# A change to a kernel

A Trainium2 kernel in raw Bass. Each change is traced through the code before it is run; then its result is given, and at the end why.

## The inputs

The reference program's inputs, by name, type and shape:

~~~text
x: float32 [64, 32, 512]
itok_B_3_7: int32 [64]
itok_B_2_6: int32 [64]
L0_cond_weight: float32 [8, 512, 512]
L0_ffn_gate: float32 [8, 16]
L0_ffn_kernel: float32 [512, 512]
L0_ffn_bias: float32 [512]
L0_ffn_lora_A: float32 [16, 32, 512]
L0_ffn_lora_B: float32 [16, 512, 32]
L0_ffn_lora_A_shared: float32 [32, 512]
L0_ffn_lora_B_shared: float32 [512, 32]
L1_cond_W_gate: float32 [1376, 512]
L1_cond_W_up: float32 [1376, 512]
L1_cond_W_down: float32 [512, 1376]
L1_cond_A_gate: float32 [1, 16, 16, 512]
L1_cond_B_gate: float32 [1, 16, 1376, 16]
L1_cond_A_up: float32 [1, 16, 16, 512]
L1_cond_B_up: float32 [1, 16, 1376, 16]
L1_cond_A_down: float32 [1, 16, 16, 1376]
L1_cond_B_down: float32 [1, 16, 512, 16]
L1_ffn_W: float32 [512, 512]
L1_ffn_b: float32 [512]
L1_ffn_A: float32 [64, 512]
L1_ffn_B: float32 [512, 64]
L1_ffn_gate_w: float32 [4, 512]
L1_ffn_gate_b: float32 [4]
~~~

## The kernel

This version passes the check below. Parts that the changes do not touch are left out, as marked.

~~~python
from contextlib import ExitStack
import numpy as np
import concourse.bass as bass
from concourse import mybir
F32 = mybir.dt.float32
F32R = mybir.dt.float32r
I32 = mybir.dt.int32
U32 = mybir.dt.uint32
ACT = mybir.ActivationFunctionType
ALU = mybir.AluOpType
AX = mybir.AxisListType
P = 128
# ... lines 13 to 21 left out
F = 1376
NF = -(-F // P)
N_ADP, RANK1 = 16, 16
GI = P // RANK1
GT = GI * ITEM_T
RANKS = (8, 16, 32, 64)
RMAX = RANKS[-1]
NR = len(RANKS)
RS = RMAX + NR
LINKS = 9 + NR
TB = 512
NTB = TOKENS // TB
NGT = TB // GT
# ... lines 35 to 44 left out
HALF = P // 2
FAR = 1000.0
CONST_W = {
    "adapter_no": N_ADP, "adapter_eighth": N_COND, "before": ITEMS, "ones": P, "fours": ITEMS // BI,
    "slot_no": SLOTS, "delta": RANK0, "item_no": P, "dummy": SLOTS, "quadrant": BI, "row_in_item": 1, "ident": P,
    "own_group": GROUPS, "heads": ITEMS,
    "group_mask": TB, "bin_end": NBIN, "half_slot": ITEMS, "own_row": NBIN, "fill_row": NBIN, "slot_of_row": 1,
    "chunk_row": NF, "fix_row": 2,
# ... lines 53 to 60 left out
def constants():
# ... lines 62 to 67 left out
    put("ident", np.eye(P))
# ... lines 69 to 83 left out
    slot = p % HALF // RANK1
# ... lines 85 to 90 left out
    put("chunk_row", np.arange(NF)[None] * N_ADP * RANK1 + p % RANK1)
    put("fix_row", np.concatenate([3 * (p % RANK1) + p // HALF, 3 * (p % RANK1) + 2], 1))
    return c
def two_layers(nc, a, out):
    with ExitStack() as ctx:
        base = -(-nc.sbuf_base // 64) * 64
        top = {"at": base}
        def sb(name, shape, dt, at=None):
            size = 4 * int(np.prod(shape[1:]))
            if at is None:
                at = top["at"]
                top["at"] = at + -(-size // 32) * 32
            return nc.alloc_sbuf_tensor_at(name, list(shape), dt, offset=at)
# ... lines 104 to 133 left out
        h0_at = top["at"]
        h0 = sb("h0", [P, RING, D], F32)
        tok1 = sb("tok1", [P, SUB, D], F32, at=h0_at)
        bd_hi, bd_lo = pair("bd", [P, NGT, D], at=h0_at)
        s1_at = top["at"]
        ra_raw = sb("ra_raw", [P, C, RS], F32)
        ra_lo = sb("ra_lo", [P, C, RS], F32R, at=s1_at)
# ... lines 141 to 147 stand in the diff
        cand = sb("cand", [P, NBIN, N_ADP], F32, at=s1_at + 8 * NBIN * N_ADP)
        at_b = {"at": s1_at}
        def small(name, shape, dt=F32):
            size = 4 * int(np.prod(shape[1:]))
            at = at_b["at"]
            at_b["at"] = at + -(-size // 32) * 32
            assert at_b["at"] <= s1_at + 4 * (C * RS + D)
# ... lines 155 to 191 left out
        idx_s = sb("idx_s", [P, NBLK], U32)
# ... lines 193 to 269 left out
        fix_a = sb("fix_a", [P, NGT, D], F32)
        fix_b = sb("fix_b", [P, NGT, D], F32)
        tg_hi, tg_lo = pair("tg", [P, 2, TB])
        assert top["at"] <= w_at
        top["at"] = w_at
        gu_at = top["at"]
        gu_hi, gu_lo = pair("gu", [P, 2, 2 * D])
        htb_hi, htb_lo = pair("htb", [P, C, TB], at=gu_at)
        at_hi, at_lo = pair("at", [P, NGT, D])
        assert top["at"] == w_at + 3 * slot_bytes
        gu_raw = sb("gu_raw", [P, 2 * D], F32)
# ... lines 281 to 286 stand in the diff
        tm = sb("tm", [P, 2, TB], F32)
        mexp = sb("mexp", [P, SUB, RMAX], F32, at=tm_at)
        td_at = top["at"]
        td_hi, td_lo = pair("td", [P, TB])
        r64_hi, r64_lo = pair("r64", [P, TB], at=td_at)
        ra_hi = sb("ra_hi", [P, C, RS], F32R)
        rb = sb("rb", [2 * RMAX, D], F32R)
# ... lines 294 to 299 left out
        psX = psum("psX", [P, TB])
        H0_BANK = (psX, psT, psG, psU)
        A_BANK = (psG, psU)
        HT0 = ((ht0_hi, ht0_lo), (ht1_hi, ht1_lo))
        HT2 = ((hta_hi, hta_lo), (htb_hi, htb_lo))
        TOK = (tok0, tok1)
        def cst(name, rows=P):
            return const[0:rows, CONST_AT[name]:CONST_AT[name] + CONST_W[name]]
        def sixteen(rows=P):
# ... lines 309 to 314 stand in the diff
            ids1_f sel1_ps onehot1_s count1_ps perm1_s pos1_ps item1_ready mask1_ready idx_tab_ready x_all_in
            gsel_f sh_hi_s g_hi_s la_hi_s la_lo_s lb_hi_s lb_lo_s sh_lo_s g_lo_s
            kern_ps kfold_s kern_f kern_hi kern_lo aeff_ps beff_ps aeff_done beff_even beff_odd
            w_hi_s w_lo_s xs_hi xs_lo c_ps c_out0 c_out1 c_st0 c_st1 c_st2 c_st3
# ... lines 319 to 325 stand in the diff
        S = {n: sem(n) for n in names}
        block = ctx.enter_context(nc.Block())
        def value(eng, count):
            return count if isinstance(count, int) else eng.to_reg(count)
        def alone(eng):
            eng.wait_ge(S["const_in"], 16)
        def last(fc, before=0):
            return isinstance(fc, int) and fc == NF - 1 - before
        def chunks(eng, body, head, tail):
            rounds = (NF - head - tail) // UNROLL
            for fc in range(head):
                body(fc, fc // 2, fc % 2)
            with eng.Fori(0, rounds) as i:
                for k in range(head, head + UNROLL):
                    body(UNROLL * i + k, UNROLL // 2 * i + k // 2, k % 2)
            for fc in range(head + UNROLL * rounds, NF):
                body(fc, fc // 2, fc % 2)
# ... lines 343 to 362 left out
        def ae_of(t):
            return a_eff[:, :, t * R2:t * R2 + R2].unsqueeze(2).broadcast_to([P, C, 2, R2])
        def doubled(ae):
            return ae[:].rearrange("p c (k n) -> p c k n", k=2)
        def tokens_of(t):
            return slice(t * TB, t * TB + TB)
        @block.sync
        def _(sp):
# ... lines 371 to 376 left out
            def load_w(k):
                e = sp.value_load(w_order[0:1, k:k + 1], min_val=0, max_val=N_COND - 1)
                sp.dma_start(w_raw[:, k, :], a["cond_w"][bass.ds(e, 1), :, :].rearrange("e p n -> (e p) n")
# ... lines 380 to 404 left out
            def load_gu(fc, n):
                sp.wait_ge(S["gu_hi_s"], n)
                sp.wait_ge(S["gu_lo_s"], n)
                sp.dma_start(gu_raw[:], a["gu"][bass.ds(fc, 1), :, :].rearrange("f p n -> (f p) n")
                             ).then_inc(S["gu_in"], 16)
            load_h0(0)
            load_h0(1)
            load_gu(0, 0)
            load_h0(2)
# ... lines 414 to 420 stand in the diff
                sp.dma_start(rb_raw[0:RMAX], a["rb"]).then_inc(S["late_in"], 16)
                sp.dma_start(rb_raw[RMAX:2 * RMAX], a["rb"]).then_inc(S["late_in"], 16)
            def body(t):
                def load(fc, j, par):
                    n = NF * t + fc
                    if not last(fc):
                        load_gu(fc + 1, n + 1)
                    sp.wait_ge(S["dn_hi_s"], n)
                    sp.wait_ge(S["dn_lo_s"], n)
                    sp.dma_start(dn_raw[:], a["dn"][bass.ds(fc, 1), :, :].rearrange("f p n -> (f p) n")
                                 ).then_inc(S["dn_in"], 16)
                chunks(sp, load, 2, 1)
                if t < NTB - 1:
                    load_gu(0, NF * t + NF)
# ... lines 435 to 444 left out
        def _(pool):
            def low(dst, x, hi, s):
                pool.tensor_tensor(dst, x, hi, ALU.subtract).then_inc(s, 1)
            def scatter(b):
                ring = b % RING
                pool.indirect_dma_start(h0_dram, bass.IndirectOffsetOnAxis(idx_s[:, b:b + 1], 0), h0[:, ring, :], None
                                        ).then_inc(S[f"c_st{ring}"], 16)
            pool.wait_ge(S["idx_ready"], 1)
            for b in range(NBLK):
# ... lines 454 to 460 stand in the diff
                pool.wait_ge(S["bd_lo_s"], t)
                for k, dst in enumerate((fix_a, fix_b)):
                    for g in range(NGT):
# ... lines 464 to 509 stand in the diff
                body(t)
        @block.scalar
        def _(act):
            def high(dst, x, s):
                act.activation(dst, x, ACT.Copy).then_inc(s, 1)
            act.dma_start(ids1[:], a["ids1"]).then_inc(S["ids1_in"], 16)
            act.wait_ge(S["shared_in"], 16)
            high(sh_hi[:], sh[:], S["sh_hi_s"])
# ... lines 518 to 522 left out
            def high_w(e):
                act.wait_ge(S[f"w_in{e}"], 16)
                high(w_hi[:, e, :], w_raw[:, e, :], S["w_hi_s"])
            def high_xs(b, at=None):
# ... lines 527 to 529 left out
                for j in range(BI):
                    high(xs_hi[:, b % AHEAD, :, j, :], x_all[:, :, bass.ds(at[j], ITEM_T)], S["xs_hi"])
# ... lines 532 to 544 left out
            for c in range(C):
                high(w_hi[:, 0, c * D:c * D + D], w_raw[:, 0, c * D:c * D + D], S["w_hi_s"])
            high_xs(2)
            high_w(1)
            for b in range(NBLK):
# ... lines 550 to 555 left out
                if b == NBLK - AHEAD:
                    act.wait_ge(S["lora_a_in"], 16)
                    multiplied(act, 16)
                    high(la_hi[:], lora_a[:], S["la_hi_s"])
            act.wait_ge(S["gsel_f"], 1)
            high(g_hi[:], gsel[:], S["g_hi_s"])
            multiplied(act)
            act.wait_ge(S["lora_b_in"], 16)
            high(lb_hi[:], lora_b[:], S["lb_hi_s"])
# ... lines 565 to 570 left out
            high(doubled(ae_hi), ae_of(0), S["ae_s"])
            high(k_hi[:], kraw[:], S["kern_hi"])
# ... lines 573 to 576 left out
            high(be[0:R2], b_eff[:, 0, :], S["be_s"])
            def high_h0(t):
                for c in range(C):
                    act.wait_ge(S["h0t_ps"], C * t + c + 1)
                    high(HT0[t % 2][0][:, c, :], H0_BANK[c][:], S["h0t_hi"])
            def high_gu(par, n, free):
                act.wait_ge(S["gu_in"], 16 * (n + 1))
                act.wait_ge(S["up_ps"], free)
                high(gu_hi[:, par, :], gu_raw[:], S["gu_hi_s"])
            def high_bu(par, gathers):
                act.wait_ge(S[f"ab_in{par}"], 16 * NGT * gathers)
                high(bu[:, par], ab[:, par, :, P:STAB], S["bu_hi_s"])
            def high_at(t):
                for g in range(NGT):
                    act.wait_ge(S["at_ps"], NGT * t + g + 1)
                    high(at_hi[:, g, :], A_BANK[g][:], S["at_hi_s"])
            high_h0(0)
            for t in range(NTB):
                act.wait_ge(S["t0_m"], t + 1)
                high(r64_hi[:], r64_a[:], S["t0_hi"])
                if t < NTB - 1:
                    act.wait_ge(S["t0_ps"], t + 1)
                    high(doubled(ae_hi), ae_of(t + 1), S["ae_s"])
# ... lines 600 to 603 left out
                    high(be[0:R2], b_eff[:, t + 1, :], S["be_s"])
            def high_x1(t, at):
                act.wait_ge(S["x1_f"], C * NTB)
                act.wait_ge(S["up_ps"], NF * t)
                for j, col in enumerate(at):
                    i = j * ITEM_T
                    high(x1_hi[:, :, i:i + ITEM_T], x_all[:, :, bass.ds(col, ITEM_T)], S["x1_hi_s"])
            def high_tg(t, k):
                act.wait_ge(S["tg_m"], 4 * t + 2 * k + 2)
                high(tg_hi[:, k, :], tm[:, k, :], S["tg_hi_s"])
            def put_h(t, at):
                act.wait_ge(S["h_ps"], C * t + 2)
                for j, col in enumerate(at):
                    i = j * ITEM_T
                    act.activation(h_all[:, 0:2, bass.ds(col, ITEM_T)], psD[:, 0:2, i:i + ITEM_T], ACT.Copy
# ... lines 619 to 629 left out
            def body(t):
                taken, placed = [], []
                def step(fc, j, par):
                    n = NF * t + fc
                    first = isinstance(fc, int) and fc == 0
                    if not first and not last(fc):
                        high_gu(1 - par, n + 1, n)
# ... lines 637 to 643 stand in the diff
                        taken.extend(block_cols(act, t + 1))
                    if last(fc):
                        placed.extend(block_cols(act, t))
                    act.wait_ge(S["gate_ps"], n + 1)
                    act.wait_ge(S["act_f_s"], n)
                    act.activation(silu[:], psG[:], ACT.Silu).then_inc(S["silu_s"], 1)
                    act.wait_ge(S["act_f_s"], n + 1)
                    high(act_hi[:, par, :], act_f[:], S["act_hi_s"])
                    if first:
                        act.wait_ge(S["fix_in"], 64 * (t + 1))
                        act.wait_ge(S["h_ps"], C * t)
                        high(bd_hi[:], fix_b[:], S["bd_hi_s"])
                    if first and t == 2:
                        act.wait_ge(S["late_in"], 64)
                        high(wf_hi[:], wf_raw[:], S["wf_hi_s"])
                        high(ra_hi[:], ra_raw[:], S["wf_hi_s"])
                        high(rb[:], rb_raw[:], S["wf_hi_s"])
                chunks(act, step, 1, 1)
# ... lines 662 to 665 left out
                high(td_hi[:], tm[:, 1, :], S["td_hi_s"])
                if t < NTB - 1:
                    high_gu(0, NF * t + NF, NF * t + NF)
                    high_bu(0, (NF // 2 + 1) * (t + 1) + 1)
                    high_tg(t + 1, 0)
                    high_tg(t + 1, 1)
                    high_gu(1, NF * t + NF + 1, NF * t + NF)
                    high_bu(1, NF // 2 * (t + 1) + 1)
# ... lines 674 to 676 left out
            def high_h(t):
                act.wait_ge(S["lin_ps"], max(t - 1, 0))
                for c in range(C):
                    high(HT2[t % 2][0][:, c, :], h_all[:, c, tokens_of(t)], S["h_hi_s"])
# ... lines 681 to 684 left out
            for t in range(NTB):
                act.wait_ge(S["r_ps"], t + 1)
                act.activation(scores[RMAX:RS, :], psX[RMAX:RS, :], ACT.Identity,
                               bias=bias[RMAX:RS, 2 * C:2 * C + 1]).then_inc(S["r_sb"], 1)
                act.activation(scores[0:RMAX, :], psX[0:RMAX, :], ACT.Copy).then_inc(S["r_sb"], 1)
# ... lines 690 to 692 left out
                high(r64_hi[:], r64[:], S["xa_hi"])
# ... lines 694 to 696 left out
        def _(dve):
            def low(dst, x, hi, s):
                dve.tensor_tensor(dst, x, hi, ALU.subtract).then_inc(s, 1)
# ... lines 700 to 711 left out
            low(sh_lo[:], sh[:], sh_hi[:], S["sh_lo_s"])
# ... lines 713 to 719 left out
            then(dve.tensor_tensor(over[:], psX[0:ITEMS, N_COND:2 * N_COND].unsqueeze(2)
                                   .broadcast_to([ITEMS, N_COND, ITEMS // BI]),
                                   cst("fours", ITEMS).unsqueeze(1).broadcast_to([ITEMS, N_COND, ITEMS // BI]),
                                   ALU.is_gt))
            then(dve.tensor_reduce(nblk[:], over[:], AX.X, ALU.add))
            then(dve.scalar_tensor_tensor(out=key[:], in0=nblk[:], scalar=-1.0, in1=cst("adapter_eighth", ITEMS),
                                          op0=ALU.mult, op1=ALU.add))
            then(dve.tensor_tensor(ahead[:], key[:].unsqueeze(1).broadcast_to(square),
                                   key[:].unsqueeze(2).broadcast_to(square), ALU.is_lt))
            both(dve.tensor_tensor(earlier[:], nblk[:].unsqueeze(1).broadcast_to(square), ahead[:], ALU.mult),
                 dve.tensor_reduce(w_slot[:], ahead[:], AX.X, ALU.add))
            square[0] = 1
            both(dve.tensor_reduce(start[:], earlier[:], AX.X, ALU.add),
                 dve.tensor_tensor(at_slot[:], w_slot[0:1].unsqueeze(1).broadcast_to(square),
                                   cst("adapter_no", 1)[:, 0:N_COND].unsqueeze(2).broadcast_to(square), ALU.is_equal))
            both(dve.scalar_tensor_tensor(out=place[:], in0=start[:], scalar=float(BI), in1=psX[0:ITEMS, 0:N_COND],
                                          op0=ALU.mult, op1=ALU.add),
                 dve.tensor_tensor(order_n[:], at_slot[:],
                                   cst("adapter_no", 1)[:, 0:N_COND].unsqueeze(1).broadcast_to(square), ALU.mult))
            both(dve.tensor_tensor(own[:], place[:], onehot[:], ALU.mult),
# ... lines 740 to 743 left out
            then(dve.scalar_tensor_tensor(out=own_w[:], in0=w_slot[:], scalar=float(1 - N_COND), in1=onehot[:],
                                          op0=ALU.add, op1=ALU.mult))
            dve.tensor_reduce(item_w[:], own_w[:], AX.X, ALU.add).then_inc(S["item_w_s"], 1)
            dve.wait_ge(S["sel1_ps"], 1)
            then(dve.tensor_tensor(sel1[:], psU[0:ITEMS, 2 * N_ADP:2 * N_ADP + GROUPS], cst("own_group", ITEMS), ALU.mult))
# ... lines 749 to 752 left out
            dve.tensor_scalar(item_at[:], psT[0:1, 0:SLOTS], float(ITEM_T), None, ALU.mult).then_inc(S["item_ready"], 1)
# ... lines 754 to 761 left out
            def count_bins():
                then(dve.tensor_tensor(tri[:], cst("adapter_no").unsqueeze(1).broadcast_to(across),
                                       cst("adapter_no").unsqueeze(2).broadcast_to(across), ALU.is_le))
# ... lines 765 to 767 left out
                for k in range(2):
                    then(dve.tensor_tensor(pre[:, k], miss[:, k].unsqueeze(1).broadcast_to(across), tri[:], ALU.mult))
                then(dve.tensor_reduce(upto[:], pre[:], AX.X, ALU.add))
            def fill_bins():
                both(dve.tensor_tensor(below[:], upto[:], miss[:], ALU.subtract),
                     dve.tensor_tensor(far[:], upto[:, 0].unsqueeze(1).broadcast_to(across),
                                       upto[:, 1].unsqueeze(2).broadcast_to(across), ALU.is_lt))
                then(dve.scalar_tensor_tensor(out=cand[:], in0=far[:], scalar=FAR,
                                              in1=upto[:, 0].unsqueeze(1).broadcast_to(across),
                                              op0=ALU.mult, op1=ALU.add))
                both(dve.tensor_reduce(least[:], cand[:], AX.X, ALU.min),
                     dve.tensor_tensor(step_z[:], upto[:, 1], below[:, 0], ALU.subtract))
                both(dve.tensor_tensor(short[:], least[:], upto[:, 1], ALU.subtract),
                     dve.scalar_tensor_tensor(out=step_h[:], in0=miss[:, 1], scalar=0.0, in1=step_z[:],
                                              op0=ALU.is_gt, op1=ALU.mult))
                both(dve.scalar_tensor_tensor(out=short_h[:], in0=miss[:, 1], scalar=0.0, in1=short[:],
                                              op0=ALU.is_gt, op1=ALU.mult),
                     dve.tensor_tensor(from_z[:], below[:, 0], step_h[:], ALU.add))
                then(dve.tensor_tensor(room[:], miss[:, 0], short_h[:], ALU.add))
            def find_fillers():
                then(dve.tensor_tensor(far[:], upto[:, 1].unsqueeze(1).broadcast_to(across),
                                       from_z[:].unsqueeze(2).broadcast_to(across), ALU.is_le))
                both(dve.tensor_tensor(cand[:], far[:], upto[:, 1].unsqueeze(1).broadcast_to(across), ALU.mult),
# ... lines 791 to 795 left out
            def rank_items():
                then(dve.tensor_tensor(qm[:], rank1[:], room[0:ITEMS], ALU.add))
                then(dve.tensor_tensor(qo[:], qm[:], onehot1[:], ALU.mult))
# ... lines 799 to 801 left out
            def place_fillers():
                then(dve.scalar_tensor_tensor(out=past[:], in0=first4[0:ITEMS], scalar=rank_m[:], in1=fills[:],
                                              op0=ALU.is_le, op1=ALU.mult))
                both(dve.scalar_tensor_tensor(out=hit[:], in0=end4[0:ITEMS], scalar=rank_m[:], in1=past[:],
                                              op0=ALU.is_gt, op1=ALU.mult),
                     dve.tensor_tensor(moved[:], cst("bin_end", ITEMS), end4[0:ITEMS], ALU.subtract))
                both(dve.tensor_tensor(hit_at[:], hit[:], moved[:], ALU.mult),
                     dve.scalar_tensor_tensor(out=own_at[:], in0=room[0:ITEMS], scalar=float(BI),
                                              in1=cst("bin_end", ITEMS), op0=ALU.add, op1=ALU.subtract))
                then(dve.tensor_tensor(own_in[:], own_at[:], onehot1[:], ALU.mult))
            def place_items():
                then(dve.scalar_tensor_tensor(out=there[:], in0=own_in[:], scalar=is_own[:], in1=hit_at[:],
                                              op0=ALU.mult, op1=ALU.subtract))
                both(dve.tensor_reduce(less[:], there[:], AX.X, ALU.add),
                     dve.tensor_scalar(is_fill[:], is_own[:], -1.0, 1.0, ALU.mult, ALU.add))
# ... lines 817 to 819 left out
                dve.tensor_scalar(perm1_f[:], perm1[:], is_fill[:], None, ALU.mult).then_inc(S["perm1_s"], 1)
            def item_places():
                dve.wait_ge(S["pos1_ps"], 1)
                dve.tensor_scalar(item1_at[:], psX[0:1, 0:ITEMS], float(ITEM_T), None, ALU.mult
                                  ).then_inc(S["item1_ready"], 1)
                then(dve.tensor_tensor(slot1[:], psX[:, ITEMS:2 * ITEMS], cst("half_slot"), ALU.add))
                dve.tensor_scalar(mask1[:], slot1[:], cst("slot_of_row"), 0.5, ALU.is_equal, ALU.mult
                                  ).then_inc(S["mask1_ready"], 1)
            def gather_rows():
                then(dve.tensor_scalar(row_f[:], filler[:], float(N_ADP - 1), None, ALU.min))
                then(dve.tensor_tensor(row_b[:], row_f[:], cst("fill_row"), ALU.mult))
                then(dve.tensor_tensor(row_g[:], row_b[:], cst("own_row"), ALU.add))
                then(dve.tensor_reduce(idx_base[:], row_g[:].rearrange("p (g k) -> p g k", k=2), AX.X, ALU.add))
                dve.tensor_tensor(idx_tab[:], idx_base[:].unsqueeze(2).broadcast_to([P, GROUPS, NF]),
                                  cst("chunk_row").unsqueeze(1).broadcast_to([P, GROUPS, NF]), ALU.add
                                  ).then_inc(S["idx_tab_ready"], 1)
# ... lines 836 to 841 stand in the diff
                then(dve.tensor_tensor(dummy[:], empty[:], cst("dummy"), ALU.mult))
                then(dve.tensor_tensor(item_s[:], item_g[:], dummy[:], ALU.add))
                then(dve.tensor_tensor(sel_s[:], item_s[:].rearrange("p (b j) -> p b j", j=BI),
                                       cst("quadrant").unsqueeze(1).broadcast_to([P, NBLK, BI]), ALU.mult))
                then(dve.tensor_reduce(row_s[:], sel_s[:], AX.X, ALU.add))
                dve.tensor_scalar(idx_s[:], row_s[:], float(ITEM_T), cst("row_in_item"), ALU.mult, ALU.add
                                  ).then_inc(S["idx_ready"], 1)
            def low_w(e):
                dve.wait_ge(S["w_hi_s"], split_w(e))
                low(w_lo[:, e, :], w_raw[:, e, :], w_hi[:, e, :], S["w_lo_s"])
            def low_xs(b, at=None):
                at = at or item_cols(dve, b)
                for j in range(BI):
                    dve.wait_ge(S["xs_hi"], BI * b + j + 1)
                    low(xs_lo[:, b % AHEAD, :, j, :], x_all[:, :, bass.ds(at[j], ITEM_T)],
# ... lines 857 to 868 left out
            for c in range(C):
                dve.wait_ge(S["w_hi_s"], c + 1)
                low(w_lo[:, 0, c * D:c * D + D], w_raw[:, 0, c * D:c * D + D], w_hi[:, 0, c * D:c * D + D], S["w_lo_s"])
            low_xs(2)
            low_w(1)
            for b in range(NBLK):
# ... lines 875 to 884 left out
                if b == NBLK - AHEAD:
                    dve.wait_ge(S["gate_in"], 16)
                    dve.tensor_tensor(gsel[:].rearrange("p k (g r) -> p (k g) r", r=RANK0),
                                      cst("delta").unsqueeze(1).broadcast_to([P, 4 * GROUPS, RANK0]),
                                      gate_v[:].rearrange("p k g -> p (k g)").unsqueeze(2)
                                      .broadcast_to([P, 4 * GROUPS, RANK0]), ALU.mult).then_inc(S["gsel_f"], 1)
                    dve.wait_ge(S["la_hi_s"], 1)
                    low(la_lo[:], lora_a[:], la_hi[:], S["la_lo_s"])
                if b == NBLK - AHEAD + 1:
                    dve.wait_ge(S["g_hi_s"], 1)
                    low(g_lo[:], gsel[:], g_hi[:], S["g_lo_s"])
            dve.wait_ge(S["lb_hi_s"], 1)
            low(lb_lo[:], lora_b[:], lb_hi[:], S["lb_lo_s"])
            count_bins()
            dve.wait_ge(S["ae_s"], 1)
            low(doubled(ae_lo), ae_of(0), doubled(ae_hi), S["ae_l"])
            dve.wait_ge(S["kern_hi"], 1)
            low(k_lo[:], kraw[:], k_hi[:], S["kern_lo"])
# ... lines 903 to 905 left out
            def low_h0(t):
                hi, lo = HT0[t % 2]
                for c in range(C):
                    dve.wait_ge(S["h0t_hi"], C * t + c + 1)
                    low(lo[:, c, :], H0_BANK[c][:], hi[:, c, :], S["h0t_lo"])
            low_h0(0)
            def first_layer(t):
# ... lines 913 to 918 left out
                dve.tensor_tensor(r64_a[:], psX[:], cst("group_mask"), ALU.mult).then_inc(S["t0_m"], 1)
                dve.wait_ge(S["be_s"], t + 1)
                low(be[R2:2 * R2], b_eff[:, t, :], be[0:R2], S["be_l"])
                dve.wait_ge(S["t0_hi"], t + 1)
                low(r64_lo[:], r64_a[:], r64_hi[:], S["t0_lo"])
                if t < NTB - 1:
                    dve.wait_ge(S["ae_s"], t + 2)
                    low(doubled(ae_lo), ae_of(t + 1), doubled(ae_hi), S["ae_l"])
# ... lines 927 to 950 left out
            def low_at(t):
                for g in range(NGT):
                    dve.wait_ge(S["at_hi_s"], NGT * t + g + 1)
                    low(at_lo[:, g, :], A_BANK[g][:], at_hi[:, g, :], S["at_lo_s"])
            def low_bu(par, n):
                dve.wait_ge(S["bu_hi_s"], n + 1)
                low(bu[HALF:P, par], ab[HALF:P, par, :, P:STAB], bu[HALF:P, par], S["bu_lo_s"])
# ... lines 958 to 960 left out
            def low_x1(t, at):
                for j, col in enumerate(at):
                    i = j * ITEM_T
                    dve.wait_ge(S["x1_hi_s"], TB // ITEM_T * t + j + 1)
                    low(x1_lo[:, :, i:i + ITEM_T], x_all[:, :, bass.ds(col, ITEM_T)], x1_hi[:, :, i:i + ITEM_T],
                        S["x1_lo_s"])
            def masked(dst, ps, r, t, s):
                items = TB // ITEM_T
                dve.tensor_tensor(dst.rearrange("p (i n) -> p i n", n=ITEM_T), ps.rearrange("p (i n) -> p i n", n=ITEM_T),
                                  mask1[r, t * items:t * items + items].unsqueeze(2)
                                  .broadcast_to([r.stop - r.start, items, ITEM_T]), ALU.mult).then_inc(s, 1)
            upper, lower = slice(0, HALF), slice(HALF, P)
            def mask_tg(t, k):
                dve.wait_ge(S["tg_ps"], t + 1)
                src = (upper, lower)[k]
                for half in (upper, lower):
                    masked(tm[half, k, :], psX[src, :], src, t, S["tg_m"])
            def low_tg(t, k):
                dve.wait_ge(S["tg_hi_s"], 2 * t + k + 1)
                low(tg_lo[:, k, :], tm[:, k, :], tg_hi[:, k, :], S["tg_lo_s"])
# ... lines 981 to 985 left out
            def put_h(t, at):
                dve.wait_ge(S["h_ps"], C * t + C)
                for j, col in enumerate(at):
                    i = j * ITEM_T
                    dve.tensor_copy(h_all[:, 2:4, bass.ds(col, ITEM_T)], psD[:, 2:4, i:i + ITEM_T]
# ... lines 991 to 994 left out
            open_tg(0)
            def body(t):
                taken, placed = [], []
                def step(fc, j, par):
                    n = NF * t + fc
                    first = isinstance(fc, int) and fc == 0
# ... lines 1001 to 1008 stand in the diff
                    if last(fc):
                        placed.extend(block_cols(dve, t))
                    dve.wait_ge(S["silu_s"], n + 1)
                    dve.wait_ge(S["up_ps"], n + 1)
                    dve.wait_ge(S["act_lo_s"], n)
                    dve.tensor_tensor(act_f[:], psU[:], silu[:], ALU.mult).then_inc(S["act_f_s"], 1)
                    dve.wait_ge(S["act_hi_s"], n + 1)
                    low(act_lo[:, par, :], act_f[:], act_hi[:, par, :], S["act_lo_s"])
                    if first and t == 2:
                        dve.wait_ge(S["wf_hi_s"], 3)
                        low(wf_lo[:], wf_raw[:], wf_hi[:], S["wf_lo_s"])
                        low(ra_lo[:], ra_raw[:], ra_hi[:], S["wf_lo_s"])
                        low(rb[RMAX:2 * RMAX], rb_raw[RMAX:2 * RMAX], rb[RMAX:2 * RMAX], S["wf_lo_s"])
                chunks(dve, step, 1, 1)
                if t < NTB - 1:
                    low_x1(t + 1, taken)
                dve.wait_ge(S["td_ps"], NF * (t + 1))
                dve.wait_ge(S["tg_lo_s"], 2 * (t + 1))
                masked(tm[:, 1, :], psT[:], slice(0, P), t, S["td_m"])
# ... lines 1028 to 1030 left out
                low(td_lo[:], tm[:, 1, :], td_hi[:], S["td_lo_s"])
                if t < NTB - 1:
                    dve.wait_ge(S["td_lo_s"], t + 1)
                    open_tg(t + 1)
                    low_bu(0, NF * t + NF)
# ... lines 1036 to 1038 left out
            def low_h(t):
                hi, lo = HT2[t % 2]
                for c in range(C):
                    dve.wait_ge(S["h_hi_s"], C * t + c + 1)
                    low(lo[:, c, :], h_all[:, c, tokens_of(t)], hi[:, c, :], S["h_lo_s"])
# ... lines 1044 to 1046 left out
            def second_layer(t):
# ... lines 1048 to 1063 left out
                link(dve.tensor_tensor(prob, e, soft[:, 5, :, 1:2].broadcast_to([P, SUB, NR]), ALU.mult))
                link(dve.tensor_reduce(soft[:, 6, :, 0], prob, AX.X, ALU.max))
                link(dve.reciprocal(soft[:, 6, :, 1], soft[:, 6, :, 0]))
                dve.tensor_tensor(soft[:, 7, :, 0], soft[:, 6, :, 0], soft[:, 6, :, 1], ALU.mult)
                link(dve.tensor_tensor(soft[:, 8], prob, soft[:, 6, :, 0:1].broadcast_to([P, SUB, NR]), ALU.is_ge))
                link(dve.tensor_scalar(soft[:, 9], soft[:, 8], -1.0, 1.0, ALU.mult, ALU.add))
                link(dve.tensor_copy(soft[:, 10, :, 0], soft[:, 7, :, 0]))
                for k in range(1, NR):
                    link(dve.tensor_tensor(soft[:, 10, :, k], soft[:, 10, :, k - 1], soft[:, 9, :, k - 1], ALU.mult))
# ... lines 1073 to 1075 left out
                for k, hi in enumerate(RANKS):
# ... lines 1077 to 1084 left out
                for k in range(2):
                    dve.tensor_tensor(r64[k * RMAX:(k + 1) * RMAX], psU[0:RMAX, :], scores[0:RMAX, :], ALU.mult
                                      ).then_inc(S["xa_m"], 1)
                dve.wait_ge(S["xa_hi"], t + 1)
                low(r64_lo[:], r64[:], r64_hi[:], S["xa_lo"])
# ... lines 1090 to 1097 left out
        def _(pe):
            ident = cst("ident")
# ... lines 1100 to 1109 left out
            al = slice(None)
            pe.wait_ge(S["const_in"], 16)
            pe.wait_ge(S["ids_f"], 1)
            pe.matmul(psX[0:ITEMS, 0:N_COND], cst("before", ITEMS), onehot[:], start=True, stop=True)
            pe.matmul(psX[0:ITEMS, N_COND:2 * N_COND], cst("ones", ITEMS)[:, 0:ITEMS], onehot[:],
                      start=True, stop=True).then_inc(S["sort_ps1"], 1)
            def fold(c):
                pe.wait_ge(S["sh_lo_s"], 1)
                product(psD[:, c, :], both(sh_hi, sh_lo, al, 0, slice(c * P, c * P + P)),
# ... lines 1119 to 1139 left out
            def cond(b, e):
                if b == 0:
                    pass
                elif b < W_EVERY * N_COND:
                    count = value(pe, e + C)
                    alone(pe)
                    pe.wait_ge(S["w_lo_s"], count)
# ... lines 1147 to 1154 left out
                for c in range(C):
                    if b == 0:
                        pe.wait_ge(S["w_lo_s"], c + 1)
                    w = [v[:, bass.ds(e, 1), c * D:(c + 1) * D].rearrange("p e n -> p (e n)") for v in (w_hi, w_lo)]
# ... lines 1159 to 1161 left out
                    mm = pe.matmul(ps, xh, w[1], start=False, stop=c == C - 1)
                mm.then_inc(S["c_ps"], 1)
# ... lines 1164 to 1171 left out
            for c in range(C):
                ps = (psG, psU)[c // 2][:, (c % 2) * 256:(c % 2) * 256 + 256]
                for k in range(4):
                    mm = product(ps, both(la_hi, la_lo, al, k, slice(c * P, c * P + P)),
                                 both(g_hi, g_lo, al, k, al), k == 0, k == 3)
                if c % 2:
                    mm.then_inc(S["aeff_ps"], 1)
# ... lines 1179 to 1181 left out
            for j in range(NTB // 2):
                for k in range(4):
                    mm = product(psD[:, j, :], both(g_hi, g_lo, al, k, slice(j * P, j * P + P)),
                                 both(lb_hi, lb_lo, al, k, al), k == 0, k == 3)
                mm.then_inc(S["beff_ps"], 1)
            pe.wait_ge(S["aeff_done"], 2)
            def turn_h0(t):
                pe.wait_ge(S[f"h0_in{t % 2}"], 16 * (t // 2 + 1))
                pe.wait_ge(S["t0_m"], t)
                for c in range(C):
                    for s in range(SUB):
                        mm = pe.transpose(H0_BANK[c][:, s * P:s * P + P], TOK[t % 2][:, s, c * P:c * P + P], ident)
                    mm.then_inc(S["h0t_ps"], 1)
            turn_h0(0)
            def first_layer(t):
                hi, lo = HT0[t % 2]
                def kern(o):
# ... lines 1199 to 1204 left out
                    for c in range(C):
                        product(psD[:, o, :], both(k_hi, k_lo, al, c, slice(o * P, o * P + P)),
# ... lines 1207 to 1211 left out
                for c in range(C):
                    pe.wait_ge(S["h0t_lo"], C * t + c + 1)
                    mm = product(psX[:], both(ae_hi, ae_lo, al, c, al), both(hi, lo, al, c, al), c == 0, c == C - 1)
                mm.then_inc(S["t0_ps"], 1)
                kern(0)
                if t == NTB - 1:
                    pe.wait_ge(S["t0_m"], NTB)
                    pe.wait_ge(S["perm1_s"], 1)
                    pe.matmul(psX[:, 0:ITEMS], cst("item_no", ITEMS), perm1[:], start=True, stop=True)
                    pe.matmul(psX[:, ITEMS:2 * ITEMS], cst("ones", ITEMS), perm1_f[:], start=True, stop=True
# ... lines 1222 to 1235 left out
            def turn_a(t):
                pe.wait_ge(S["fix_in"], 64 * (t + 1))
                pe.wait_ge(S["silu_s"], NF * t)
                pe.wait_ge(S["act_f_s"], NF * t)
                for g in range(NGT):
                    for c in range(C):
                        mm = pe.transpose(A_BANK[g][:, c * P:c * P + P], fix_a[:, g, c * P:c * P + P], ident)
                    mm.then_inc(S["at_ps"], 1)
            for t in range(NTB):
                first_layer(t)
            def ranks(t):
                pe.wait_ge(S["item1_ready"], 1)
                pe.wait_ge(S["mask1_ready"], 1)
                pe.wait_ge(S["ad_lo_s"], NF * t)
                pe.wait_ge(S["at_lo_s"], NGT * (t + 1))
                for g in range(NGT):
                    cols = slice(g * GT, g * GT + GT)
                    pe.wait_ge(S["x1_lo_s"], TB // ITEM_T * t + GI * (g + 1))
                    for c in range(C):
                        mm = product(psX[:, cols], both(at_hi, at_lo, al, g, slice(c * P, c * P + P)),
                                     both(x1_hi, x1_lo, al, c, cols), g == 0 and c == 0, c == C - 1)
                mm.then_inc(S["tg_ps"], 1)
            ranks(0)
            def body(t):
                def down(par, n, opens, closes):
# ... lines 1261 to 1263 left out
                    for g in range(NGT):
                        cols = slice(g * GT, g * GT + GT)
                        mm = stacked(psT[:, cols], ad[:, par, g * P:g * P + P], act_hi[:, par, cols],
                                     act_lo[:, par, cols], opens and g == 0, closes)
                    mm.then_inc(S["td_ps"], 1)
                    pe.wait_ge(S["dn_lo_s"], n)
                    for o in range(C):
                        mm = product(psD[:, o, :], both(dn_hi, dn_lo, al, par, slice(o * P, o * P + P)),
                                     both(act_hi, act_lo, al, par, al), opens, False)
                    mm.then_inc(S["dn_ps"], 1)
                def step(fc, j, par):
                    n = NF * t + fc
                    first = isinstance(fc, int) and fc == 0
                    def turn_down():
# ... lines 1278 to 1286 stand in the diff
                            product(ps[:], both(gu_hi, gu_lo, al, par, slice(at, at + P)),
                                    both(x1_hi, x1_lo, al, c, al), c == 0, False)
                    pe.wait_ge(S["bu_hi_s"], n + 1)
                    if not first:
                        turn_down()
                    pe.wait_ge(S["gu_lo_s"], n + 1)
                    pe.wait_ge(S["silu_s"], n)
                    gate_or_up(0, psG)
                    if first:
                        turn_down()
                    pe.wait_ge(S["act_f_s"], n)
                    gate_or_up(1, psU)
                    if first:
                        pe.wait_ge(S["tg_lo_s"], 2 * t + 2)
                    pe.wait_ge(S["bu_lo_s"], n + 1)
                    for k, (ps, s) in enumerate(((psG, "gate_ps"), (psU, "up_ps"))):
                        for g in range(NGT):
                            cols = slice(g * GT, g * GT + GT)
                            mm = stacked(ps[:, cols], bu[:, par, g, k * P:k * P + P], tg_hi[:, k, cols],
                                         tg_lo[:, k, cols], False, True)
                        mm.then_inc(S[s], 1)
                    if isinstance(fc, int) and fc == 1:
                        pe.wait_ge(S["td_m"], t)
                        pe.wait_ge(S["h_out0"], TB // ITEM_T * t)
                        pe.wait_ge(S["h_out1"], TB // ITEM_T * t)
                    if not first:
                        down(1 - par, n, isinstance(fc, int) and fc == 1, False)
                chunks(pe, step, 2, 1)
                if t < NTB - 1:
                    turn_a(t + 1)
                down((NF - 1) % 2, NF * (t + 1), False, True)
# ... lines 1318 to 1322 left out
                for o in range(C):
                    for g in range(NGT):
                        cols = slice(g * GT, g * GT + GT)
                        mm = product(psD[:, o, cols], both(bd_hi, bd_lo, al, g, slice(o * P, o * P + P)),
                                     both(td_hi, td_lo, al, cols), False, True)
                    mm.then_inc(S["h_ps"], 1)
            for t in range(NTB):
                body(t)
            def routed(t):
                hi, lo = HT2[t % 2]
                pe.wait_ge(S["r_sb"], 2 * t)
                for c in range(C):
                    pe.wait_ge(S["h_lo_s"], C * t + c + 1)
                    mm = product(psX[0:RS, :], both(ra_hi, ra_lo, al, c, al), both(hi, lo, al, c, al),
                                 c == 0, c == C - 1)
                mm.then_inc(S["r_ps"], 1)
            def second_layer(t):
                hi, lo = HT2[t % 2]
                def linear(o):
                    if t:
                        pe.wait_ge(S["out_v"], C * (t - 1) + o + 1)
                    for c in range(C):
                        mm = product(psD[:, o, :], both(wf_hi, wf_lo, al, c, slice(o * P, o * P + P)),
                                     both(hi, lo, al, c, al), c == 0, False)
                    return mm
                linear(0)
                pe.wait_ge(S["r_sb"], 2 * t + 1)
                for s in range(SUB):
                    mm = pe.transpose(psG[:, s * NR:(s + 1) * NR], scores[RMAX:RS, s * P:(s + 1) * P],
                                      ident[RMAX:RS, RMAX:RS])
                mm.then_inc(S["sc_ps"], 1)
# ... lines 1354 to 1357 left out
                for s in range(SUB):
                    pe.transpose(psU[0:RMAX, s * P:(s + 1) * P], mexp[:, s, :], ident).then_inc(S["mask_ps"], 1)
# ... lines 1360 to 1371 left out
def kernel(**inputs):
# ... lines 1373 to 1378 left out
    def padded(w, axis):
        width = [(0, 0)] * w.ndim
        width[axis] = (0, NF * P - F)
# ... lines 1382 to 1389 left out
    gu = gu.reshape(2, NF, P, C, P).transpose(1, 4, 0, 3, 2)
    dn = padded(v["L1_cond_W_down"], 1).reshape(D, NF, P).transpose(1, 2, 0)
    ab = np.stack([
# ... lines 1393 to 1395 left out
    ]).reshape(3, N_ADP * RANK1, NF, P).transpose(2, 1, 0, 3)
    fix = np.stack([v["L1_cond_A_gate"][0], v["L1_cond_A_up"][0], v["L1_cond_B_down"][0].transpose(0, 2, 1)], 2)
    arrays = {
# ... lines 1399 to 1413 left out
        "gu": gu.reshape(NF, P, 2 * D),
        "dn": dn,
        "ab": ab.reshape(NF * N_ADP * RANK1, STAB),
# ... lines 1417 to 1426 left out
~~~

## The check

Each version is built for the chip and then run in the instruction-level simulator with its race detector on. The run must end, and the outputs must be finite and agree with the reference within bounds. A version can fail by a data race, a semaphore race, a deadlock, NaN or inf, wrong values, a read of memory that it has not written, or a refusal by the build. The simulator fills memory that was never written with NaN and refuses most reads of bytes that still belong to an earlier tile.

## Change 1, to the kernel above

~~~diff
--- before.py
+++ after.py
@@ -141,7 +141,6 @@
         rb_raw = sb("rb_raw", [P, D], F32)
         idx_tab = sb("idx_tab", [P, GROUPS, NF], U32)
         idx_fix = sb("idx_fix", [P, GROUPS, 2], U32)
-        idx_row = sb("idx_row", [P, 2, NGT], U32)
         tri = sb("tri", [P, NBIN, N_ADP], F32, at=s1_at)
         pre = sb("pre", [P, 2, NBIN, N_ADP], F32, at=s1_at + 4 * NBIN * N_ADP)
         far = sb("far", [P, NBIN, N_ADP], F32, at=s1_at + 4 * NBIN * N_ADP)
@@ -281,6 +280,8 @@
         dn_raw = sb("dn_raw", [P, D], F32)
         dn_hi, dn_lo = pair("dn", [P, 2, D])
         ab = sb("ab", [P, 2, NGT, STAB], F32)
+        ad_raw = sb("ad_raw", [P, 2, P], F32)
+        idx_down = sb("idx_down", [P, NTB, NF], U32)
         bu = sb("bu", [P, 2, NGT, 2 * P], F32R)
         ad = sb("ad", [P, 2, NGT * P], F32R)
         tm_at = top["at"]
@@ -309,6 +310,7 @@
             return [rows, NBIN, N_ADP]
         h0_dram = nc.dram_tensor("h0_scratch", [TOKENS + SLOTS * ITEM_T, D], F32, kind="Internal").ap()
         fix_rows = a["fix"].rearrange("n (k d) -> (n k) d", k=3)
+        a_rows = a["ab"].rearrange("n (k d) -> (n k) d", k=3)
         names = """ids0_in const_in shared_in gate_in small_in ids1_in lora_a_in lora_b_in kraw_in late_in
             w_in0 w_in1 w_in2 w_in3 w_in4 w_in5 w_in6 w_in7
             ids_f sort_v perm_s item_w_s sort_ps1 sort_ps2 sort_ps3 order_ready item_ready blk_ready idx_ready
@@ -319,7 +321,7 @@
             wf_hi_s wf_lo_s
             h0_in0 h0_in1 h0t_ps h0t_hi h0t_lo ae_s be_s ae_l be_l t0_ps t0_m t0_hi t0_lo x1_ps x1_f x1_hi_s x1_lo_s
             fix_in at_ps at_hi_s at_lo_s tg_ps tg_m tg_hi_s tg_lo_s bd_hi_s bd_lo_s
-            idx_r gu_in dn_in ab_in0 ab_in1 gu_hi_s gu_lo_s bu_hi_s bu_lo_s dn_hi_s dn_lo_s
+            gu_in dn_in ab_in0 ab_in1 ad_in0 ad_in1 gu_hi_s gu_lo_s bu_hi_s bu_lo_s dn_hi_s dn_lo_s
             ad_ps ad_hi_s ad_lo_s gate_ps up_ps silu_s act_f_s act_hi_s act_lo_s td_ps dn_ps
             td_m td_hi_s td_lo_s h_ps h_out0 h_out1 h_hi_s h_lo_s r_ps r_sb sc_ps sc_v exp_s soft_v mexp_s mask_ps
             xa_m xa_hi xa_lo lin_ps out_ps out_v out_st""".split()
@@ -414,7 +416,7 @@
             load_h0(3)
             def load_second():
                 sp.wait_ge(S["x1_f"], C * NTB)
-                sp.wait_ge(S["idx_tab_ready"], 2)
+                sp.wait_ge(S["idx_tab_ready"], 4)
                 sp.wait_ge(S["mask1_ready"], 1)
                 sp.dma_start(wf_raw[:], a["wf"]).then_inc(S["late_in"], 16)
                 sp.dma_start(ra_raw[:], a["ra"]).then_inc(S["late_in"], 16)
@@ -454,7 +456,7 @@
                 evacuated(pool, b)
                 scatter(b)
             multiplied(pool)
-            pool.wait_ge(S["idx_tab_ready"], 2)
+            pool.wait_ge(S["idx_tab_ready"], 4)
             def fixed(t):
                 pool.wait_ge(S["at_ps"], NGT * t)
                 pool.wait_ge(S["bd_hi_s"], t)
@@ -464,46 +466,42 @@
                         pool.indirect_dma_start(dst[:, g, :], None, fix_rows,
                                                 bass.IndirectOffsetOnAxis(idx_fix[:, NGT * t + g, k:k + 1], 0)
                                                 ).then_inc(S["fix_in"], 16)
-            def rows(t, fc, par, n):
-                pool.tensor_copy(idx_row[:, par, :].unsqueeze(2), idx_tab[:, NGT * t:NGT * t + NGT, bass.ds(fc, 1)]
-                                 ).then_inc(S["idx_r"], 1)
-                count = value(pool, n + 1)
-                alone(pool)
-                pool.wait_ge(S["idx_r"], count)
+            def rows(t, fc):
+                par = fc % 2
                 for g in range(NGT):
                     pool.indirect_dma_start(ab[:, par, g, :], None, a["ab"],
-                                            bass.IndirectOffsetOnAxis(idx_row[:, par, g:g + 1], 0)
+                                            bass.IndirectOffsetOnAxis(idx_tab[:, NGT * t + g, fc:fc + 1], 0)
                                             ).then_inc(S[f"ab_in{par}"], 16)
+                pool.indirect_dma_start(ad_raw[:, par, :], None, a_rows,
+                                        bass.IndirectOffsetOnAxis(idx_down[:, t, fc:fc + 1], 0)
+                                        ).then_inc(S[f"ad_in{par}"], 16)
             def low_gu(par, n):
                 pool.wait_ge(S["gu_hi_s"], n + 1)
                 low(gu_lo[:, par, :], gu_raw[:], gu_hi[:, par, :], S["gu_lo_s"])
-            def gathered(par, n):
+            def gathered(n):
                 pool.wait_ge(S["bu_hi_s"], n)
                 pool.wait_ge(S["bu_lo_s"], n)
                 pool.wait_ge(S["ad_ps"], n)
             def open_block(t):
-                gathered(0, NF * t)
-                rows(t, 0, 0, NF * t)
-                rows(t, 1, 1, NF * t + 1)
+                gathered(NF * t)
+                rows(t, 0)
+                rows(t, 1)
                 low_gu(0, NF * t)
             def body(t):
-                def step(fc, j, par):
-                    n = NF * t + fc
+                for fc in range(NF):
+                    n, par = NF * t + fc, fc % 2
                     if not last(fc):
                         low_gu(1 - par, n + 1)
                     pool.wait_ge(S["dn_hi_s"], n + 1)
                     low(dn_lo[:, par, :], dn_raw[:], dn_hi[:, par, :], S["dn_lo_s"])
                     if not last(fc) and not last(fc, 1):
-                        used = value(pool, n + 1)
-                        alone(pool)
-                        gathered(par, used)
-                        rows(t, fc + 2, par, n + 2)
-                    if isinstance(fc, int) and fc == 0:
+                        gathered(n + 1)
+                        rows(t, fc + 2)
+                    if fc == 0:
                         pool.wait_ge(S["bd_hi_s"], t + 1)
                         low(bd_lo[:], fix_b[:], bd_hi[:], S["bd_lo_s"])
                     if last(fc, 1) and t < NTB - 1:
                         fixed(t + 1)
-                chunks(pool, step, 1, 2)
             fixed(0)
             for t in range(NTB):
                 open_block(t)
@@ -637,7 +635,8 @@
                         high_bu(1 - par, (NF // 2 + par) * t + j + par + 1)
                     act.wait_ge(S["ad_ps"], n + 1)
                     act.wait_ge(S["dn_ps"], n if first else n - 1)
-                    high(ad[:, par, :], psX[:, 0:NGT * P], S["ad_hi_s"])
+                    high(ad[:, par, :].rearrange("p (g k n) -> p g k n", g=NGT, k=2)[:, :, 0, :],
+                         psX[:, 0:P].rearrange("p (g n) -> p g n", g=NGT), S["ad_hi_s"])
                     act.wait_ge(S["dn_in"], 16 * (n + 1))
                     high(dn_hi[:, par, :], dn_raw[:], S["dn_hi_s"])
                     if last(fc, 1) and t < NTB - 1:
@@ -836,6 +835,11 @@
                 dve.scalar_tensor_tensor(out=idx_fix[:], in0=idx_base[:].unsqueeze(2).broadcast_to([P, GROUPS, 2]),
                                          scalar=3.0, in1=cst("fix_row").unsqueeze(1).broadcast_to([P, GROUPS, 2]),
                                          op0=ALU.mult, op1=ALU.add).then_inc(S["idx_tab_ready"], 1)
+                dve.wait_ge(S["idx_tab_ready"], 4)
+                by_pair = idx_tab[:].rearrange("p (t g) f -> p t g f", g=NGT)
+                for g, r in enumerate((slice(0, HALF), slice(HALF, P))):
+                    dve.tensor_scalar(idx_down[r], by_pair[r, :, g, :], 3.0, None, ALU.mult
+                                      ).then_inc(S["idx_tab_ready"], 1)
             def scatter_rows():
                 then(dve.tensor_copy(item_g[:], psT[:, 0:SLOTS]))
                 then(dve.tensor_scalar(empty[:], psT[:, SLOTS:2 * SLOTS], -1.0, 1.0, ALU.mult, ALU.add))
@@ -1001,8 +1005,8 @@
                     if not last(fc):
                         low_bu(1 - par, n + 1)
                     dve.wait_ge(S["ad_hi_s"], n + 1)
-                    lower_ad = ad[:, par, :].rearrange("p (g k n) -> p g k n", g=NGT, k=2)[:, :, 1, :]
-                    low(lower_ad, psX[:, 0:NGT * P].rearrange("p (g k n) -> p g k n", g=NGT, k=2)[:, :, 1, :], lower_ad,
+                    parts = ad[:, par, :].rearrange("p (g k n) -> p g k n", g=NGT, k=2)
+                    low(parts[:, :, 1, :], psX[:, 0:P].rearrange("p (g n) -> p g n", g=NGT), parts[:, :, 0, :],
                         S["ad_lo_s"])
                     if last(fc, 1) and t < NTB - 1:
                         taken.extend(block_cols(dve, t + 1))
@@ -1278,9 +1282,8 @@
                         if first:
                             pe.wait_ge(S["tg_m"], 4 * (t + 1))
                         pe.wait_ge(S["ad_lo_s"], n)
-                        for g in range(NGT):
-                            mm = pe.transpose(psX[:, g * P:g * P + P], ab[:, par, g, 0:P], ident)
-                        mm.then_inc(S["ad_ps"], 1)
+                        pe.wait_ge(S[f"ad_in{par}"], 16 * ((NF // 2 + 1 - par) * t + j + 1))
+                        pe.transpose(psX[:, 0:P], ad_raw[:, par, :], ident).then_inc(S["ad_ps"], 1)
                     def gate_or_up(k, ps):
                         for c in range(C):
                             at = k * D + c * P
~~~

### Trace

1. The diff, hunk by hunk.
 - `idx_row` [P, 2, NGT] U32 is removed.
 - `ad_raw` [P, 2, P] F32 and `idx_down` [P, NTB, NF] U32 are added in SBUF.
 - `a_rows` is a view of `a["ab"]` with `k=3`.
 - In the names, `idx_r` goes and `ad_in0 ad_in1` come.
 - `load_second` on SP waits `idx_tab_ready` for 4 instead of 2.
 - Pool's wait before `fixed` also goes from 2 to 4.
 - Pool's `rows`, `gathered`, `open_block` and `body` lose the index copy and the `Fori` loop. They gather straight through `idx_tab`, plus one gather into `ad_raw`.
 - ACT's `high(ad...)` reads 128 columns of psX and writes the k=0 parts of `ad`.
 - DVE's `gather_rows` gets a wait and two `tensor_scalar` that fill `idx_down`.
 - DVE's `low(ad...)` writes the k=1 parts from psX[:, 0:P].
 - PE does one transpose of `ad_raw` in place of NGT transposes of `ab`, behind a wait on `ad_in{par}`.

2. Shapes. F = 1376 and P = 128 give NF = 11. In `kernel`, `ab` is stacked from three parts of width P, so STAB = 384 and `(k d)` with k=3 gives d = 128. The old PE code transposed `ab[:, par, g, 0:P]`, the first third. Row 3·r of `a_rows` is that same third of row r, so the factor 3.0 in the new `tensor_scalar` addresses the right data. The largest index is 3·11·256 = 8448, far below 2^24, so the Vector engine's fp32 arithmetic is exact.

3. Does the packed transpose put columns where `ad` expects them? `idx_down` takes group 0 on partitions 0-63 and group 1 on 64-127, with `by_pair[r, :, g, :]`. The transpose gives psX columns 0-63 for group 0 and 64-127 for group 1. `"p (g n) -> p g n"` with g=NGT=2 gives n=64, and `ad` viewed as (g k n) with k=2 also has n=64. ACT writes the k=0 part, and DVE subtracts that part from psX into the k=1 part. The chunk term of the indices uses `p % RANK1`, and the transpose previously also gave the k=1 half from the second 64 partitions. The fill of `idx_base` per half rests on constants left out (`own_row`, `fill_row`); the old `low` computed a remainder against the same column's high part, which fits the two halves holding the same rows.

4. Does ACT's write to `ad` miss bytes that DVE or PE then reads? The k=0 bytes come from `high`, the k=1 bytes from `low`. DVE's read of k=0 is behind `dve.wait_ge(S["ad_hi_s"], n + 1)`. All of the `ad` bytes have a writer.

5. Counts for `ad_in`. PE waits 16·((NF//2 + 1 − par)·t + j + 1), with NF//2 = 5. At t=0, fc=0 (par 0, j 0) that is 16. At fc=1 (par 1, j 0) it is 16 on the other semaphore. At fc=10 (j=5) it is 96, and there are six even chunks, so six gathers have been issued. At t=1, fc=0 it is 16·7 and the seventh even gather comes from `open_block(1)`. At t=1, fc=1 it is 16·(5+1). All match the gathers issued.

6. Is `ad_raw[:, par, :]` overwritten while PE still reads it? `rows(t, fc + 2)` stands behind `gathered(n + 1)`, which waits `ad_ps` for n + 1; that increment sits on the transpose of chunk fc itself. At t=0, fc=0 the wait is 1 and the gather is for chunk 2. `open_block(t)` waits for NF·t. Also, at most one gather per parity is in flight on its semaphore. The reuse is ordered.

7. Pool's loop. The `chunks(pool, step, 1, 2)` line is replaced by a Python loop over all 11 values, so every `fc` is an int. `last(fc)` is true at 10 and `last(fc, 1)` at 9. Chunks 0 to 8 issue `rows` for 2 to 10, and chunks 9 and 10 issue none. The removed waits on `idx_r` go together with the copy they covered. `idx_tab[:, NGT * t + g, fc:fc + 1]` is a [P, 1] offset with static indices. Its writer is `gather_rows`, gated by Pool's `pool.wait_ge(S["idx_tab_ready"], 4)`.

8. Who supplies that 4? The increments of `idx_tab_ready` printed are:
 - the `tensor_tensor` into `idx_tab`, +1;
 - the `scalar_tensor_tensor` into `idx_fix`, +1;
 - the two new `tensor_scalar` into `idx_down[r]`, +1 each, in a loop over two halves.
 The total is 4, so the targets of SP and Pool are reachable only once both new instructions have completed.

9. Can the two new instructions start? Immediately before them on the same engine stands `dve.wait_ge(S["idx_tab_ready"], 4)`. At that point DVE has issued the `idx_tab` and `idx_fix` writes, giving 2. The other two increments come from instructions behind the wait in DVE's own in-order stream. Is there some other incrementer? `gather_rows` is printed whole across the page and the hunk, from `row_f` to the new loop, and neither SP, ACT, Pool nor PE shows an increment of that name. The earlier consumers waited for 2, which agrees with exactly two increments before the change. The value needed here to read `idx_tab` after its writer would be 1, and at most 2 can be reached; the line asks for 4. The semaphore stops at 2 and DVE never passes.

10. What follows from it? Pool stops at its wait for 4 before `fixed(0)`, so no `fix_in`, `ab_in` or `ad_in` increments occur. PE and ACT then stop on whatever they need from DVE or Pool. SP's `load_second` would also wait for 4. The chip has no escape from such a wait: the Trainium skill's hang-debugging page names an unsatisfiable set of semaphore waits as a usual cause of a hang. The wait lies in straight-line code, not under a condition, so it is met on every schedule.

11. Could something fail earlier? The build: the `tensor_scalar` reads and writes SBUF U32 with an immediate scalar, input and output both starting at partition 0 or 64. The transpose is fp32 [128, 128] into 128 columns of one bank. ACT and DVE reading psX is legal, and Pool touches no PSUM in the new code. The added space is 1024 bytes for `ad_raw` plus 44 bytes per token block for `idx_down`, against a small `idx_row` removed; the total cannot be formed from the printed lines. Races: the new readers of `idx_down` lie behind a wait that never opens, so none is reached. Nothing before `gather_rows` is altered.

12. Weighing. Data layout, gather counts, buffer reuse and shapes all close. The remaining fault is certain: DVE waits for 4 on a semaphore whose third and fourth increments it would itself make afterwards. The forecast is that the run stops with DVE blocked in `gather_rows` and the other engines waiting behind it, a deadlock.

Verdict before the run: it deadlocks (chance of passing: 3 in 100).

### Result

The version deadlocked.

~~~text
DeadlockException: Deadlock detected!
simulate(): machine quiescent with 53 timeline(s) still parked — deadlock:
  core 0 I-11594: parked on SemWait { wait: SyncWait { sync_type: semaphore, id: 175, ant_name: Some("h0t_lo"), wait_mode: sem_ge_imm, wait_value: Some(9), wait_reg: None }, receive_overhead_ns: 29 }
  core 0 I-11615: 
~~~

## Trying a fix

Step 9 found this fault. The message's cut list shows a wait for `h0t_lo` to reach 9, an increment DVE makes in `low_h0`, likely after `gather_rows`, where DVE stands at its own wait for 4 with only 2 increments made. The repair waits for those 2.

~~~diff
--- before.py
+++ after.py
@@ -836,5 +836,5 @@
                                          scalar=3.0, in1=cst("fix_row").unsqueeze(1).broadcast_to([P, GROUPS, 2]),
                                          op0=ALU.mult, op1=ALU.add).then_inc(S["idx_tab_ready"], 1)
-                dve.wait_ge(S["idx_tab_ready"], 4)
+                dve.wait_ge(S["idx_tab_ready"], 2)
                 by_pair = idx_tab[:].rearrange("p (t g) f -> p t g f", g=NGT)
                 for g, r in enumerate((slice(0, HALF), slice(HALF, P))):
~~~

A wait for 2 opens once `idx_tab` and `idx_fix` are written, and it orders the reads of `idx_tab` after its write. The two `tensor_scalar` then bring the count to the 4 that Pool and SP want. What remains open is what the deadlock hid: the SBUF total has already passed the build, while the packed halves rest on `own_row` and `fill_row`, and the order of the psX and `ad` accesses is untested. Chance of passing: 85 in 100.

The patched version passed the check.

The run confirms that a wait for 2 opens, that the waits for 4 on Pool and SP are then met, and that the outputs are within bounds; the patched version was not run on a chip. The patch cures the fault and gives up no part of the change. No other wait printed needs mending. The ninth increment of `h0t_lo` would come from `low_h0(2)`, while the printed `low_h0(0)` makes only the first four; that `low_h0(2)` comes after `gather_rows` was a guess, since both calls are left out.

## Why change 1 failed

The rule comes from the code: an in-order stream cannot wait for an increment that it makes only later. Before the change DVE had no printed reader of `idx_tab`, and Pool and SP waited for just the two increments then made.

A chip would hang too (not run): the wait can never be met, and the Trainium skill's page on hangs lists unsatisfiable semaphore waits as a cause.

The trace in hindsight. The forecast was right and reached the true cause. Steps 8 and 9 decided it: four increments in all, two of them behind the wait for 4.

Step 2 is wrong in one number: "The largest index is 3·11·256 = 8448". There are 11·256 = 2816 rows, the last is 2815, so the largest value in `idx_down` is 8445; the conclusion about 2^24 stands. The counts of step 5 (16, 96, 16·7, 16·6) hold on recount.

Step 3 leaned on left-out constants, step 9 on no unseen incrementer, step 10 on the unseen call of `gather_rows`. The patched version differs from the failing one only in the wait's value, so the check accepts the packed transpose, the gathers and the space left open in steps 3 and 11.

To carry over. When a change adds increments to a semaphore or raises its waits, count for each wait the increments that can happen before it; of an engine's own increments, a wait on that engine may count only those issued ahead of it.
